# A change to a kernel

A Trainium2 kernel in Tile for eight cores. Each change is traced through the code before it is run; then its result is given, and at the end why.

## The inputs

From the reference program:

~~~python
kernel_name = 'mk_conv_seq_d2_conv_nchw512_r2_df1198'
~~~

The reference program's inputs, by name, type and shape, before any split over the cores:

~~~text
x: bfloat16 [4, 256, 32, 32]
L0_conv_wq: bfloat16 [256, 256]
L0_conv_wk: bfloat16 [256, 256]
L0_conv_wv: bfloat16 [256, 256]
L0_conv_dw_kernel: bfloat16 [768, 1, 5, 5]
L0_conv_pw_kernel: bfloat16 [768, 8, 1, 1]
L0_conv_proj_kernel: bfloat16 [256, 512, 1, 1]
L0_conv_bn_gamma: bfloat16 [256]
L0_conv_bn_beta: bfloat16 [256]
L0_conv_bn_mean: bfloat16 [256]
L0_conv_bn_var: bfloat16 [256]
L1_conv_f_w: bfloat16 [256, 256]
L1_conv_f_b: bfloat16 [256]
L1_conv_g_w: bfloat16 [256, 256]
L1_conv_g_b: bfloat16 [256]
L1_conv_h_w: bfloat16 [256, 256]
L1_conv_h_b: bfloat16 [256]
L1_conv_o_w: bfloat16 [256, 256]
L1_conv_o_b: bfloat16 [256]
~~~

## The kernel

This version passes the check below.

~~~python
import ml_dtypes
import numpy as np
from concourse import bass, mybir
from concourse.kernels.custom_comms.operand import DstId, remote_transfer
from concourse.libnrt import PhysicalAddress, get_dma_mask_from_physical, logical_to_physical_core_id
BF = mybir.dt.bfloat16
F32 = mybir.dt.float32
AF = mybir.ActivationFunctionType
ALU = mybir.AluOpType
AX = mybir.AxisListType
POOL = mybir.EngineType.Pool
G8 = [list(range(8))]
BN_EPS = 1e-5
NORM_EPS = 1e-5
ATT_EPS = 1e-15
NT = 8
NG = 4
def input_shard_spec():
    return {
        "x": (("core_a", "core_b"), None, None, None),
        "L0_conv_wk": ("hbm", None),
        "L0_conv_dw_kernel": ("hbm", None, None, None),
        "L0_conv_pw_kernel": ("hbm", None, None, None),
    }
def phys(arm, rank):
    lg = arm.logical - arm.logical % 8 + rank
    return logical_to_physical_core_id(lg, arm.node_id_4, trn_type="TRN2")
def route(arm, rank):
    ph = phys(arm, rank)
    return PhysicalAddress.from_phys(ph), get_dma_mask_from_physical(phys(arm, arm.logical % 8), ph)
def mask_to_zero(arm, rank):
    return get_dma_mask_from_physical(phys(arm, rank), phys(arm, 0))
def first_engines(mask, n):
    es = [e for e in range(16) if mask >> e & 1][:n]
    return sum(1 << e for e in es)
def const_table():
    p = np.arange(128)
    ident = np.eye(128)
    mask8 = (p[:, None] // 8 == p[None, :] // 8)
    fold = (p[:, None] % 32 == np.arange(32)[None, :])
    mask32 = ((p[:, None] % 32) // 8 == np.arange(32)[None, :] // 8)
    e = np.arange(33)
    maskb = (p[:, None, None] // 32 == np.arange(4)[None, :, None]) & ((e[None, None, :] == 32) | ((p[:, None, None] % 32) // 8 == e[None, None, :] // 8))
    rep = (p[:, None] % 32 == p[None, :] % 32)
    return np.concatenate([ident, mask8, fold, mask32, maskb.reshape(128, 132), rep], axis=1).astype(ml_dtypes.bfloat16)
def kernel(tc, ins, outs):
    nc = tc.nc
    pid = nc.partition_id()
    half = pid & 1
    with (
        tc.sbuf_pool(name="sb", bufs=1) as sb,
        tc.sbuf_pool(name="wk", bufs=2) as wkp,
        tc.psum_pool(name="pd", bufs=2) as pd,
        tc.psum_pool(name="pg", bufs=4) as pg,
        tc.manual_schedule(),
    ):
        body(tc, nc, pid, half, ins, outs[0], sb, wkp, pd, pg)
def body(tc, nc, pid, half, ins, out, sb, wkp, pd, pg):
    def T(shape, name, dt=BF):
        return sb.tile(shape, dt, name=name)
    def D2():
        return pd.tile([128, 2, 512], F32, name="d2", tag="d2")
    def B1(shape=(128, 512), dt=F32):
        return pg.tile(list(shape), dt, name="b1", tag="b1")
    mm = nc.tensor.matmul
    act = nc.scalar.activation
    V = nc.vector
    w5 = T([128, 5, 256], "w5")
    xs = T([128, 2, 1024], "xs")
    cst = T([128, 580], "cst")
    dw = T([128, 3, 25], "dw")
    pw = T([128, 3, 8], "pw")
    tab = nc.inline_tensor(const_table(), name="ctab")
    xv = ins["x"][0].rearrange("(t p) h w -> p t (h w)", p=128)
    dwv = ins["L0_conv_dw_kernel"].rearrange("(h t d) o a b -> t h d (o a b)", t=3, d=8)
    pwv = ins["L0_conv_pw_kernel"].rearrange("(h t d) i a b -> t h d (i a b)", t=3, d=8)
    nc.sync.dma_start(out=w5[:, 0:2, :], in_=ins["L0_conv_wq"].rearrange("(s p) c -> p s c", p=128))
    nc.scalar.dma_start(out=cst[:, 0:288], in_=tab[:, 0:288])
    nc.gpsimd.dma_start(out=pw[:, 1, :], in_=pwv[1])
    nc.gpsimd.dma_start(out=dw[:, 1, :], in_=dwv[1])
    nc.sync.dma_start(out=w5[:, 2, :], in_=ins["L0_conv_wk"][:, :])
    nc.scalar.dma_start(out=w5[:, 3:5, :], in_=ins["L0_conv_wv"].rearrange("(s p) c -> p s c", p=128))
    nc.sync.dma_start(out=xs[:, :, 0:512], in_=xv[:, :, 0:512])
    nc.scalar.dma_start(out=xs[:, :, 512:1024], in_=xv[:, :, 512:1024])
    for t in (2, 0):
        nc.sync.dma_start(out=pw[:, t, :], in_=pwv[t])
        nc.sync.dma_start(out=dw[:, t, :], in_=dwv[t])
    nc.scalar.preload_act_table_set("natural_log_exp_and_others")
    nc.sync.dma_start(out=cst[:, 288:580], in_=tab[:, 288:580])
    wn = {}
    for k in ("f", "g", "h", "o"):
        wn[k] = T([128, 2, 256], "w_" + k)
        nc.sync.dma_start(out=wn[k][:], in_=ins[f"L1_conv_{k}_w"].rearrange("(t p) c -> p t c", p=128))
    projn = T([128, 2, 512], "projn")
    nc.sync.dma_start(out=projn[:], in_=ins["L0_conv_proj_kernel"].rearrange("(t p) k a b -> p t (k a b)", p=128))
    vec = {}
    for k in ("L0_conv_bn_var", "L0_conv_bn_gamma", "L0_conv_bn_mean", "L0_conv_bn_beta", "L1_conv_f_b", "L1_conv_h_b", "L1_conv_o_b"):
        vec[k] = T([128, 2], "v_" + k)
        nc.sync.dma_start(out=vec[k][:], in_=ins[k].rearrange("(t p) -> p t", p=128))
    ident = cst[:, 0:128]
    mask8 = cst[:, 128:256]
    fold = cst[:, 256:288]
    mask32 = cst[:, 288:320]
    maskb = cst[:, 320:452].rearrange("p (c m) -> p c m", m=33)
    rep = cst[:, 452:580]
    eps_bn = T([128, 1], "eps_bn", F32)
    eps_at = T([128, 1], "eps_at", F32)
    warm = T([128, 512], "warm")
    V.memset(warm[:], 0.0)
    V.memset(eps_bn[:], BN_EPS)
    V.memset(eps_at[:], ATT_EPS)
    pads = [T([128, 36, 2, 18], f"pad{t}") for t in range(3)]
    W = [T([128, 6, 6, 2, 2, 32], f"W{t}") for t in range(3)]
    VT = T([128, NT, 129], "VT")
    VTc = T([128, 8, 4, 33], "VTc")
    PO = nc.gpsimd
    def clear(t, e):
        e.memset(W[t][:, 5, :, 0, :, :], 0.0)
        e.memset(W[t][:, 0, :, 1, :, :], 0.0)
        e.memset(W[t][:, :, 5, :, 0, :], 0.0)
        e.memset(W[t][:, :, 0, :, 1, :], 0.0)
        e.memset(pads[t][:, 0:2, :, :], 0.0)
        e.memset(pads[t][:, 34:36, :, :], 0.0)
        e.memset(pads[t][:, :, :, 0:1], 0.0)
        e.memset(pads[t][:, :, :, 17:18], 0.0)
    clear(1, V)
    clear(2, PO)
    wps = B1()
    for _ in range(8):
        mm(wps[:], warm[:, 0:128], warm[:], start=True, stop=True)
    pwf = T([128, 3, 16, 8], "pwf")
    pwT = T([128, 3, 32], "pwT")
    def pointwise(t):
        V.tensor_tensor(
            pwf[:, t, :, :],
            pw[:, t, :].unsqueeze(1).to_broadcast([128, 16, 8]),
            mask8.rearrange("p (g c) -> p g c", c=8),
            ALU.mult,
        )
        pwp = B1()
        mm(pwp[:, 0:32], pwf[:, t, :, :].rearrange("p g c -> p (g c)"), fold, start=True, stop=True)
        V.tensor_copy(pwT[:, t, :], pwp[:, 0:32])
    def phase(t, py, px):
        return W[t][:, py:py + 5, px:px + 5, py, px, :]
    def taps(t, engs):
        V.tensor_tensor(
            phase(t, 0, 0),
            dw[:, t, :].rearrange("p (a b) -> p a b", b=5).unsqueeze(3).to_broadcast([128, 5, 5, 32]),
            pwT[:, t, :].unsqueeze(1).unsqueeze(1).to_broadcast([128, 5, 5, 32]),
            ALU.mult,
        )
        for i, e in enumerate(engs):
            dst = phase(t, (i + 1) // 2, (i + 1) % 2)
            if e == "a":
                act(dst, phase(t, 0, 0), AF.Copy)
            elif e == "v":
                V.tensor_copy(dst, phase(t, 0, 0))
            else:
                PO.tensor_copy(dst, phase(t, 0, 0))
    qr = T([128, 1024], "qr")
    def qkv(t, engs):
        for h in range(2):
            ps = B1()
            for ct in range(2):
                mm(ps[:], WT[:, ct, t, :], xs[:, ct, h * 512:(h + 1) * 512], start=ct == 0, stop=ct == 1)
            dst = pads[t][:, 2 + 16 * h:18 + 16 * h, :, 1:17]
            src = ps[:].rearrange("p (a x b) -> p a b x", x=16, b=2)
            if engs[h] == "a":
                act(dst, src, AF.Copy)
            else:
                V.tensor_copy(dst, src)
            if t == 0:
                act(qr[:, h * 512:(h + 1) * 512], ps[:], AF.Relu)
    def conv(t, acc, lo, hi):
        for k in range(lo, hi):
            iy, ix = divmod(k, 6)
            for r in range(4):
                mm(
                    acc[r // 2][:, r % 2, 0:256],
                    W[t][32 * r:32 * r + 32, iy, ix, :, :, :].rearrange("p a b m -> p (a b m)"),
                    pads[t][32 * r:32 * r + 32, iy:iy + 31:2, ix % 2, ix // 2:ix // 2 + 16],
                    start=k == 0,
                    stop=k == 35,
                )
    pointwise(1)
    taps(1, "vvp")
    clear(0, PO)
    PO.memset(VT[:, :, 128:129], 1.0)
    PO.memset(VTc[:, :, :, 32:33], 1.0)
    WT = T([128, 2, 3, 128], "WT")
    for ct in range(2):
        tp = B1((128, 1024), BF)
        for s in range(5):
            nc.tensor.transpose(tp[:, s * 128:(s + 1) * 128], w5[:, s, ct * 128:(ct + 1) * 128], ident)
        act(
            WT[:, ct, :, :].rearrange("p t (h d) -> p t h d", d=8),
            tp[:, bass.ds(half * 256, 384)].rearrange("p (h t d) -> p t h d", t=3, d=8),
            AF.Copy,
        )
    for _ in range(3):
        mm(wps[:], warm[:, 0:128], warm[:], start=True, stop=True)
    qkv(1, "av")
    qkv(2, "aa")
    qkv(0, "aa")
    kacc = [D2(), D2()]
    conv(1, kacc, 0, 6)
    pointwise(2)
    pointwise(0)
    taps(2, "pva")
    conv(1, kacc, 6, 36)
    kc = T([128, 4, 256], "kc")
    act(kc[:, 0:2, :], kacc[0][:, :, 0:256], AF.Relu)
    V.tensor_scalar(kc[:, 2:4, :], kacc[1][:, :, 0:256], 0.0, None, ALU.max)
    KT = T([128, NT, 128], "KT")
    for n4 in range(2):
        kp, vp = B1(), B1()
        for ps, t in ((kp, 1), (vp, 2)):
            for i in range(4):
                nt = 4 * n4 + i
                for ct in range(2):
                    mm(ps[:, i * 128:(i + 1) * 128], xs[:, ct, nt * 128:(nt + 1) * 128], WT[:, ct, t, :], start=ct == 0, stop=ct == 1)
        V.tensor_scalar(KT[:, 4 * n4:4 * n4 + 4, :], kp[:].rearrange("p (i m) -> p i m", i=4), 0.0, None, ALU.max)
        act(VT[:, 4 * n4:4 * n4 + 4, 0:128], vp[:].rearrange("p (i m) -> p i m", i=4), AF.Copy)
    taps(0, "pva")
    vacc = [D2(), D2()]
    conv(2, vacc, 0, 12)
    sps = B1()
    for nt in range(NT):
        mm(sps[:, 0:129], KT[:, nt, :], VT[:, nt, :], start=nt == 0, stop=nt == NT - 1)
    Sm = T([128, 128], "Sm")
    Sk = T([128, 128], "Sk")
    ksum = T([128, 1], "ksum", F32)
    V.tensor_copy(ksum[:], sps[:, 128:129])
    V.tensor_tensor(Sm[:], sps[:, 0:128], mask8, ALU.mult)
    V.tensor_scalar(Sk[:], mask8, ksum[:], None, ALU.mult)
    conv(2, vacc, 12, 36)
    vc = T([128, 4, 256], "vc")
    act(vc[:, 0:2, :], vacc[0][:, :, 0:256], AF.Copy)
    V.tensor_copy(vc[:, 2:4, :], vacc[1][:, :, 0:256])
    raw_mine = T([128, 1024], "raw_mine")
    lnd = T([128, 1024], "lnd", F32)
    rden = T([128, 1024], "rden")
    nps = []
    for h in range(2):
        sl = slice(h * 512, (h + 1) * 512)
        dps = B1()
        mm(dps[:], Sk[:], qr[:, sl], start=True, stop=True)
        act(lnd[:, sl], dps[:], AF.Ln, bias=eps_at[:])
        act(rden[:, sl], lnd[:, sl], AF.Exp, scale=-1.0)
        nps.append(B1())
        mm(nps[h][:], Sm[:], qr[:, sl], start=True, stop=True)
        V.tensor_tensor(raw_mine[:, sl], nps[h][:], rden[:, sl], ALU.mult)
    def tokens(src, evac):
        tp = B1((128, 1024), BF)
        for r in range(4):
            for j in range(2):
                i = 2 * r + j
                nc.tensor.transpose(tp[:, i * 128:(i + 1) * 128], src[:, r, j * 128:(j + 1) * 128], ident)
        evac(tp)
    KTc = T([128, 8, 128], "KTc")
    tokens(kc, lambda tp: V.tensor_copy(KTc[:].rearrange("p i m -> p (i m)"), tp[:]))
    qacc = [D2(), D2()]
    conv(0, qacc, 0, 12)
    tokens(vc, lambda tp: V.tensor_copy(VTc[:, :, :, 0:32], tp[:].rearrange("p (i c m) -> p i c m", i=8, c=4)))
    lnv = T([128, 2], "lnv", F32)
    inv = T([128, 2], "inv", F32)
    shift = T([128, 2], "shift", F32)
    act(lnv[:], vec["L0_conv_bn_var"][:], AF.Ln, bias=eps_bn[:])
    act(inv[:], lnv[:], AF.Exp, scale=-0.5)
    V.tensor_tensor(inv[:], inv[:], vec["L0_conv_bn_gamma"][:], ALU.mult)
    V.tensor_tensor(shift[:], inv[:], vec["L0_conv_bn_mean"][:], ALU.mult)
    V.tensor_tensor(shift[:], vec["L0_conv_bn_beta"][:], shift[:], ALU.subtract)
    projs = T([128, 2, 512], "projs")
    projT = T([128, 4, 256], "projT")
    for cot in range(2):
        V.tensor_scalar(projs[:, cot, :], projn[:, cot, :], inv[:, cot:cot + 1], None, ALU.mult)
    conv(0, qacc, 12, 20)
    scp = [B1(), B1()]
    for r in range(4):
        for j in range(2):
            mm(scp[r // 2][:, (r % 2) * 132:(r % 2) * 132 + 132], KTc[:, 2 * r + j, :],
               VTc[:, 2 * r + j, :, :].rearrange("p c m -> p (c m)"), start=j == 0, stop=j == 1)
    scm = T([128, 4, 4, 33], "scm")
    for k in range(2):
        V.tensor_tensor(scm[:, 2 * k:2 * k + 2, :, :], scp[k][:, 0:264].rearrange("p (r c m) -> p r c m", r=2, c=4),
                        maskb.unsqueeze(1).to_broadcast([128, 2, 4, 33]), ALU.mult)
    conv(0, qacc, 20, 28)
    ppt = B1((128, 1024), BF)
    for cot in range(2):
        for kt in range(4):
            nc.tensor.transpose(ppt[:, kt * 256 + cot * 128:kt * 256 + cot * 128 + 128], projs[:, cot, kt * 128:(kt + 1) * 128], ident)
    act(projT[:].rearrange("p k m -> p (k m)"), ppt[:], AF.Copy)
    scf = B1()
    for c in range(4):
        mm(scf[:, 0:132], rep, scm[:, :, c, :], start=c == 0, stop=c == 3)
    Smc = T([128, 4, 32], "Smc")
    Skc = T([128, 4, 32], "Skc")
    scv = scf[:, 0:132].rearrange("p (r m) -> p r m", r=4)
    V.tensor_tensor(Skc[:], scv[:, :, 32:33].to_broadcast([128, 4, 32]), mask32.unsqueeze(1).to_broadcast([128, 4, 32]), ALU.mult)
    V.tensor_copy(Smc[:], scv[:, :, 0:32])
    conv(0, qacc, 28, 36)
    qc = T([128, 4, 256], "qc")
    act(qc[:, 0:2, :], qacc[0][:, :, 0:256], AF.Relu)
    V.tensor_scalar(qc[:, 2:4, :], qacc[1][:, :, 0:256], 0.0, None, ALU.max)
    Aw = T([128, 2, 256], "Aw")
    aps = B1()
    for ct in range(2):
        for ot in range(2):
            mm(aps[:, ct * 256:(ct + 1) * 256], wn["f"][:, ot, ct * 128:(ct + 1) * 128], wn["g"][:, ot, :], start=ot == 0, stop=ot == 1)
    V.tensor_copy(Aw[:].rearrange("p t m -> p (t m)"), aps[:])
    owT = T([128, 2, 256], "owT")
    otp = B1((128, 1024), BF)
    for cot in range(2):
        for kt in range(2):
            nc.tensor.transpose(otp[:, kt * 256 + cot * 128:kt * 256 + cot * 128 + 128], wn["o"][:, cot, kt * 128:(kt + 1) * 128], ident)
    V.tensor_copy(owT[:].rearrange("p t m -> p (t m)"), otp[:, 0:512])
    rawall = T([128, 2, 1024], "rawall")
    convall = [T([128, 2, 512], f"convall{h}") for h in range(2)]
    outb = [T([128, 8, 256], f"outb{g}") for g in range(4)]
    conv_mine = [T([128, 512], f"conv_mine{h}") for h in range(2)]
    with tc.collective(
        replica_groups=G8,
        shared_outs=[rawall[:]] + [c[:] for c in convall] + [o[:] for o in outb],
        sems=7,
    ) as cc:
        def pair_send(sem, src, dst):
            for arm in tc.SwitchCoreId([POOL], n=512):
                r = arm.logical % 8
                pa_s, ms = route(arm, r)
                pa_p, mp = route(arm, r ^ 1)
                es = first_engines(ms, 8)
                ep = first_engines(mp & ~es, 8)
                cc.remote_dma_fused([
                    remote_transfer(dst_ids=[DstId(pa_s.rid, pa_s.pnc)], dma_engine_mask=es, remote_sem=sem.sem, src=src, dst=dst[:, r % 2, :]),
                    remote_transfer(dst_ids=[DstId(pa_p.rid, pa_p.pnc)], dma_engine_mask=ep, remote_sem=sem.sem, src=src, dst=dst[:, r % 2, :]),
                ])
        pair_send(cc.sems[0], raw_mine[:], rawall)
        cc.wait_inc(cc.sems[0], 16, acquire=[rawall[:]])
        nd = [D2(), D2()]
        lnc = T([128, 2, 512], "lnc", F32)
        rdc = T([128, 2, 512], "rdc")
        for h in range(2):
            for S, o in ((Skc, 256), (Smc, 0)):
                for c in (2 * h, 2 * h + 1):
                    for r in range(4):
                        mm(nd[h][32 * r:32 * r + 32, c % 2, o:o + 256], S[32 * c:32 * c + 32, r, :], qc[32 * c:32 * c + 32, r, :], start=True, stop=True)
        def finish(h):
            act(lnc[:, h, :].rearrange("p (a b) -> p a b", a=2), nd[h][:, :, 256:512], AF.Ln, bias=eps_at[:])
            act(rdc[:, h, :], lnc[:, h, :], AF.Exp, scale=-1.0)
            V.tensor_tensor(conv_mine[h][:].rearrange("p (y x b) -> p b y x", x=16, b=2),
                            nd[h][:, :, 0:256].rearrange("p b (y x) -> p b y x", x=16),
                            rdc[:, h, :].rearrange("p (b y x) -> p b y x", b=2, x=16), ALU.mult)
            pair_send(cc.sems[1 + h], conv_mine[h][:], convall[h])
        ohT = T([128, 2, 256], "ohT")
        ohp = B1()
        for ct in range(2):
            for kt in range(2):
                mm(ohp[:, ct * 256:(ct + 1) * 256], wn["h"][:, kt, ct * 128:(ct + 1) * 128], owT[:, kt, :], start=kt == 0, stop=kt == 1)
        finish(0)
        V.tensor_copy(ohT[:].rearrange("p t m -> p (t m)"), ohp[:])
        svp = B1()
        for t in range(2):
            for kt in range(2):
                mm(svp[:, t:t + 1], wn["g"][:, kt, t * 128:(t + 1) * 128], vec["L1_conv_f_b"][:, kt:kt + 1], start=kt == 0, stop=kt == 1)
        for t in range(2):
            for kt in range(2):
                mm(svp[:, 2 + t:3 + t], owT[:, kt, t * 128:(t + 1) * 128], vec["L1_conv_h_b"][:, kt:kt + 1], start=kt == 0, stop=kt == 1)
        gfb = T([128, 2], "gfb", F32)
        obias = T([128, 2], "obias", F32)
        V.tensor_copy(gfb[:], svp[:, 0:2])
        V.tensor_tensor(obias[:], svp[:, 2:4], vec["L1_conv_o_b"][:], ALU.add)
        finish(1)
        for h in range(2):
            cc.wait_inc(cc.sems[1 + h], 16, acquire=[convall[h][:]])
        y = T([128, 2, 1024], "y")
        st = T([128, 2, 2, 6], "st", F32)
        mv = T([128, 2, 2], "mv", F32)
        rstd = T([128, 2], "rstd", F32)
        nmu = T([128, 2], "nmu")
        yp = [[B1(), B1()], [B1(), B1()]]
        def rows(ap, h):
            return ap.rearrange("p (y b x) -> p y b x", b=2, x=32)[:, :, h, :]
        for h in range(2):
            for cot in range(2):
                cs = slice(cot * 128, (cot + 1) * 128)
                mm(yp[h][cot][:], ident, rows(xs[:, cot, :], h), start=True, stop=False)
                for j in range(2):
                    mm(yp[h][cot][:], projT[:, j, cs], rows(rawall[:, j, :], h), start=False, stop=False)
        for h in range(2):
            for cot in range(2):
                cs = slice(cot * 128, (cot + 1) * 128)
                for j in range(2):
                    mm(yp[h][cot][:], projT[:, 2 + j, cs], convall[h][:, j, :], start=False, stop=j == 1)
                act(rows(y[:, cot, :], h), yp[h][cot][:].rearrange("p (y x) -> p y x", x=32), AF.Identity, bias=shift[:, cot:cot + 1])
                V.bn_stats(st[:, cot, h, :], yp[h][cot][:])
        for cot in range(2):
            V.bn_aggr(mv[:, cot, :], st[:, cot, :, :].rearrange("p a b -> p (a b)"))
        act(rstd[:], mv[:, :, 1], AF.Ln, bias=eps_bn[:])
        act(rstd[:], rstd[:], AF.Exp, scale=-0.5)
        V.tensor_tensor(mv[:, :, 0], mv[:, :, 0], shift[:], ALU.add)
        V.tensor_tensor(nmu[:], mv[:, :, 0], rstd[:], ALU.mult)
        As = T([128, 2, 256], "As")
        for ct in range(2):
            V.tensor_scalar(As[:, ct, :], Aw[:, ct, :], rstd[:, ct:ct + 1], None, ALU.mult)
        yob = T([128, 2, 512], "yob")
        for t in range(2):
            PO.tensor_scalar(yob[:, t, :], y[:, t, bass.ds(half * 512, 512)], obias[:, t:t + 1], None, ALU.add)
        ZT = T([128, NT, 256], "ZT")
        def values(n2):
            zp = B1()
            for i in range(2):
                nt = 2 * n2 + i
                for ct in range(2):
                    mm(zp[:, i * 256:(i + 1) * 256], y[:, ct, nt * 128:(nt + 1) * 128], ohT[:, ct, :], start=ct == 0, stop=ct == 1)
            act(ZT[:, 2 * n2:2 * n2 + 2, :].rearrange("p i m -> p (i m)"), zp[:], AF.Copy)
        for n2 in range(4):
            values(n2)
        bps = B1()
        U = T([128, 2, 512], "U")
        bb = T([128, 2], "bb", F32)
        bbr = T([128, 2], "bbr", F32)
        for t in range(2):
            for ct in range(2):
                mm(bps[:, t:t + 1], Aw[:, ct, t * 128:(t + 1) * 128], nmu[:, ct:ct + 1], start=ct == 0, stop=ct == 1)
        V.tensor_tensor(bb[:], gfb[:], bps[:, 0:2], ALU.subtract)
        V.tensor_tensor(bbr[:], bb[:], rstd[:], ALU.mult)
        ups = [B1(), B1()]
        for t in range(2):
            for ct in range(2):
                mm(ups[t][:], As[:, ct, t * 128:(t + 1) * 128], y[:, ct, bass.ds(half * 512, 512)], start=ct == 0, stop=ct == 1)
        for k in range(2):
            ks = slice(k * 256, (k + 1) * 256)
            act(U[:, 0, ks], ups[0][:, ks], AF.Identity, bias=bbr[:, 0:1], scale=rstd[:, 0:1])
            V.tensor_scalar(U[:, 1, ks], ups[1][:, ks], bb[:, 1:2], rstd[:, 1:2], ALU.add, ALU.mult)
        def energy(g):
            ep = D2()
            for h in range(2):
                for ct in range(2):
                    mm(ep[:, h, :], U[:, ct, g * 128:(g + 1) * 128], y[:, ct, h * 512:(h + 1) * 512], start=ct == 0, stop=ct == 1)
            mx = wkp.tile([128, 2], F32, name="mx")
            nmx = wkp.tile([128, 1], F32, name="nmx")
            for h in range(2):
                V.tensor_reduce(mx[:, h:h + 1], ep[:, h, :], AX.X, ALU.max)
            V.tensor_reduce(nmx[:], mx[:], AX.X, ALU.max, negate=True)
            P = wkp.tile([128, 1024], BF, name="P")
            ss = wkp.tile([128, 1], F32, name="ss")
            act(P[:], ep[:].rearrange("p a b -> p (a b)"), AF.Exp, bias=nmx[:], accum_out=ss[:])
            return P, ss
        def weights(P, ss):
            V.reciprocal(ss[:], ss[:])
            V.tensor_scalar(P[:], P[:], ss[:], None, ALU.mult)
            ptp = B1((128, 1024), BF)
            PT = wkp.tile([128, 1024], BF, name="PT")
            for nt in range(NT):
                nc.tensor.transpose(ptp[:, nt * 128:(nt + 1) * 128], P[:, nt * 128:(nt + 1) * 128], ident)
            V.tensor_copy(PT[:, 0:512], ptp[:, 0:512])
            act(PT[:, 512:1024], ptp[:, 512:1024], AF.Copy)
            return PT
        fps = {}
        def result(g, PT):
            q = g // 2
            if g % 2 == 0:
                fps[q] = [B1(), B1()]
            for t in range(2):
                fp = fps[q][t]
                for nt in range(NT):
                    mm(fp[:, (g % 2) * 128:(g % 2) * 128 + 128], ZT[:, nt, t * 128:(t + 1) * 128], PT[:, nt * 128:(nt + 1) * 128], start=nt == 0, stop=nt == NT - 1)
                if g % 2:
                    send(q, t, fp)
        def send(q, t, fp):
            i = 2 * q + t
            res = T([128, 256], f"res{i}")
            V.tensor_tensor(res[:], fp[:, 0:256], yob[:, t, q * 256:(q + 1) * 256], ALU.add)
            for arm in tc.SwitchCoreId([POOL], n=512):
                r = arm.logical % 8
                pa, m = route(arm, 0)
                cc.remote_dma_fused([remote_transfer(dst_ids=[DstId(pa.rid, pa.pnc)], dma_engine_mask=m, remote_sem=cc.sems[3 + i].sem,
                                                     src=res[:], dst=outb[i][:, r, :])])
                if r == 0:
                    cc.wait_inc(cc.sems[3 + i], sum(bin(mask_to_zero(arm, k)).count("1") for k in range(8)), acquire=[outb[i][:]])
        e0 = energy(0)
        e1 = energy(1)
        p0 = weights(*e0)
        e2 = energy(2)
        p1 = weights(*e1)
        e3 = energy(3)
        result(0, p0)
        result(1, p1)
        p2 = weights(*e2)
        result(2, p2)
        p3 = weights(*e3)
        result(3, p3)
    ov = out.rearrange("b (t p) h w -> p b t (h w)", p=128)
    with tc.If(pid == 0):
        for q in range(2):
            for t in range(2):
                for jj in range(2):
                    eng = nc.sync if jj == 0 else nc.scalar
                    eng.dma_start(
                        out=ov[:, :, t, jj * 512 + q * 256:jj * 512 + q * 256 + 256],
                        in_=outb[2 * q + t][:].rearrange("p (b j) m -> p b j m", j=2)[:, :, jj, :],
                    )
~~~

## The check

Each version is built for the chip and then run in the instruction-level simulator with its race detector on. The run must end, and the outputs must be finite and agree with the reference within bounds. A version can fail by a data race, a semaphore race, a deadlock, NaN or inf, wrong values, a read of memory that it has not written, or a refusal by the build. The simulator fills memory that was never written with NaN and refuses most reads of bytes that still belong to an earlier tile. Tile gives a tile its slot at its first write; tiles of one tag take their slots in the order in which the code first writes them, while other ready work may be reordered; a deadlock over slots is found when the kernel is built.

## Change 1, to the kernel above

~~~diff
--- before.py
+++ after.py
@@ -30,6 +30,9 @@
     return PhysicalAddress.from_phys(ph), get_dma_mask_from_physical(phys(arm, arm.logical % 8), ph)
 def mask_to_zero(arm, rank):
     return get_dma_mask_from_physical(phys(arm, rank), phys(arm, 0))
+def halves(mask):
+    es = [1 << e for e in range(16) if mask >> e & 1]
+    return [sum(es[:len(es) // 2]), sum(es[len(es) // 2:])]
 def first_engines(mask, n):
     es = [e for e in range(16) if mask >> e & 1][:n]
     return sum(1 << e for e in es)
@@ -203,11 +206,11 @@
     qkv(2, "aa")
     qkv(0, "aa")
     kacc = [D2(), D2()]
-    conv(1, kacc, 0, 6)
+    conv(1, kacc, 0, 18)
     pointwise(2)
     pointwise(0)
     taps(2, "pva")
-    conv(1, kacc, 6, 36)
+    conv(1, kacc, 18, 36)
     kc = T([128, 4, 256], "kc")
     act(kc[:, 0:2, :], kacc[0][:, :, 0:256], AF.Relu)
     V.tensor_scalar(kc[:, 2:4, :], kacc[1][:, :, 0:256], 0.0, None, ALU.max)
@@ -316,12 +319,12 @@
     V.tensor_copy(owT[:].rearrange("p t m -> p (t m)"), otp[:, 0:512])
     rawall = T([128, 2, 1024], "rawall")
     convall = [T([128, 2, 512], f"convall{h}") for h in range(2)]
-    outb = [T([128, 8, 256], f"outb{g}") for g in range(4)]
+    outb = [T([128, 2, 4, 256], f"outb{g}") for g in range(4)]
     conv_mine = [T([128, 512], f"conv_mine{h}") for h in range(2)]
     with tc.collective(
         replica_groups=G8,
         shared_outs=[rawall[:]] + [c[:] for c in convall] + [o[:] for o in outb],
-        sems=7,
+        sems=8,
     ) as cc:
         def pair_send(sem, src, dst):
             for arm in tc.SwitchCoreId([POOL], n=512):
@@ -351,6 +354,22 @@
                             nd[h][:, :, 0:256].rearrange("p b (y x) -> p b y x", x=16),
                             rdc[:, h, :].rearrange("p (b y x) -> p b y x", b=2, x=16), ALU.mult)
             pair_send(cc.sems[1 + h], conv_mine[h][:], convall[h])
+        y = T([128, 2, 1024], "y")
+        st = T([128, 2, 2, 6], "st", F32)
+        mv = T([128, 2, 2], "mv", F32)
+        rstd = T([128, 2], "rstd", F32)
+        nmu = T([128, 2], "nmu")
+        yp = [[], []]
+        def rows(ap, h):
+            return ap.rearrange("p (y b x) -> p y b x", b=2, x=32)[:, :, h, :]
+        def plain(h):
+            for cot in range(2):
+                yp[h].append(B1())
+                cs = slice(cot * 128, (cot + 1) * 128)
+                mm(yp[h][cot][:], ident, rows(xs[:, cot, :], h), start=True, stop=False)
+                for j in range(2):
+                    mm(yp[h][cot][:], projT[:, j, cs], rows(rawall[:, j, :], h), start=False, stop=False)
+        plain(0)
         ohT = T([128, 2, 256], "ohT")
         ohp = B1()
         for ct in range(2):
@@ -370,31 +389,18 @@
         V.tensor_copy(gfb[:], svp[:, 0:2])
         V.tensor_tensor(obias[:], svp[:, 2:4], vec["L1_conv_o_b"][:], ALU.add)
         finish(1)
+        plain(1)
         for h in range(2):
             cc.wait_inc(cc.sems[1 + h], 16, acquire=[convall[h][:]])
-        y = T([128, 2, 1024], "y")
-        st = T([128, 2, 2, 6], "st", F32)
-        mv = T([128, 2, 2], "mv", F32)
-        rstd = T([128, 2], "rstd", F32)
-        nmu = T([128, 2], "nmu")
-        yp = [[B1(), B1()], [B1(), B1()]]
-        def rows(ap, h):
-            return ap.rearrange("p (y b x) -> p y b x", b=2, x=32)[:, :, h, :]
-        for h in range(2):
-            for cot in range(2):
-                cs = slice(cot * 128, (cot + 1) * 128)
-                mm(yp[h][cot][:], ident, rows(xs[:, cot, :], h), start=True, stop=False)
-                for j in range(2):
-                    mm(yp[h][cot][:], projT[:, j, cs], rows(rawall[:, j, :], h), start=False, stop=False)
         for h in range(2):
             for cot in range(2):
                 cs = slice(cot * 128, (cot + 1) * 128)
                 for j in range(2):
                     mm(yp[h][cot][:], projT[:, 2 + j, cs], convall[h][:, j, :], start=False, stop=j == 1)
+                V.bn_stats(st[:, cot, h, :], yp[h][cot][:])
                 act(rows(y[:, cot, :], h), yp[h][cot][:].rearrange("p (y x) -> p y x", x=32), AF.Identity, bias=shift[:, cot:cot + 1])
-                V.bn_stats(st[:, cot, h, :], yp[h][cot][:])
-        for cot in range(2):
-            V.bn_aggr(mv[:, cot, :], st[:, cot, :, :].rearrange("p a b -> p (a b)"))
+                if h:
+                    V.bn_aggr(mv[:, cot, :], st[:, cot, :, :].rearrange("p a b -> p (a b)"))
         act(rstd[:], mv[:, :, 1], AF.Ln, bias=eps_bn[:])
         act(rstd[:], rstd[:], AF.Exp, scale=-0.5)
         V.tensor_tensor(mv[:, :, 0], mv[:, :, 0], shift[:], ALU.add)
@@ -402,9 +408,11 @@
         As = T([128, 2, 256], "As")
         for ct in range(2):
             V.tensor_scalar(As[:, ct, :], Aw[:, ct, :], rstd[:, ct:ct + 1], None, ALU.mult)
+        def own(t):
+            return y[:, t, :].rearrange("p (g j m) -> p g (j m)", g=4, j=2)[:, :, bass.ds(half * 128, 128)]
         yob = T([128, 2, 512], "yob")
         for t in range(2):
-            PO.tensor_scalar(yob[:, t, :], y[:, t, bass.ds(half * 512, 512)], obias[:, t:t + 1], None, ALU.add)
+            PO.tensor_scalar(yob[:, t, :].rearrange("p (g m) -> p g m", g=4), own(t), obias[:, t:t + 1], None, ALU.add)
         ZT = T([128, NT, 256], "ZT")
         def values(n2):
             zp = B1()
@@ -413,8 +421,8 @@
                 for ct in range(2):
                     mm(zp[:, i * 256:(i + 1) * 256], y[:, ct, nt * 128:(nt + 1) * 128], ohT[:, ct, :], start=ct == 0, stop=ct == 1)
             act(ZT[:, 2 * n2:2 * n2 + 2, :].rearrange("p i m -> p (i m)"), zp[:], AF.Copy)
-        for n2 in range(4):
-            values(n2)
+        values(0)
+        values(1)
         bps = B1()
         U = T([128, 2, 512], "U")
         bb = T([128, 2], "bb", F32)
@@ -427,7 +435,7 @@
         ups = [B1(), B1()]
         for t in range(2):
             for ct in range(2):
-                mm(ups[t][:], As[:, ct, t * 128:(t + 1) * 128], y[:, ct, bass.ds(half * 512, 512)], start=ct == 0, stop=ct == 1)
+                mm(ups[t][:], As[:, ct, t * 128:(t + 1) * 128], own(ct), start=ct == 0, stop=ct == 1)
         for k in range(2):
             ks = slice(k * 256, (k + 1) * 256)
             act(U[:, 0, ks], ups[0][:, ks], AF.Identity, bias=bbr[:, 0:1], scale=rstd[:, 0:1])
@@ -437,66 +445,76 @@
             for h in range(2):
                 for ct in range(2):
                     mm(ep[:, h, :], U[:, ct, g * 128:(g + 1) * 128], y[:, ct, h * 512:(h + 1) * 512], start=ct == 0, stop=ct == 1)
-            mx = wkp.tile([128, 2], F32, name="mx")
             nmx = wkp.tile([128, 1], F32, name="nmx")
-            for h in range(2):
-                V.tensor_reduce(mx[:, h:h + 1], ep[:, h, :], AX.X, ALU.max)
-            V.tensor_reduce(nmx[:], mx[:], AX.X, ALU.max, negate=True)
+            if g in (0, 3):
+                mx = wkp.tile([128, 2], F32, name="mx")
+                for h in range(2):
+                    V.tensor_reduce(mx[:, h:h + 1], ep[:, h, :], AX.X, ALU.max)
+                V.tensor_reduce(nmx[:], mx[:], AX.X, ALU.max, negate=True)
+            else:
+                V.tensor_reduce(nmx[:], ep[:], AX.XY, ALU.max, negate=True)
             P = wkp.tile([128, 1024], BF, name="P")
             ss = wkp.tile([128, 1], F32, name="ss")
             act(P[:], ep[:].rearrange("p a b -> p (a b)"), AF.Exp, bias=nmx[:], accum_out=ss[:])
             return P, ss
-        def weights(P, ss):
+        def normalise(P, ss):
             V.reciprocal(ss[:], ss[:])
             V.tensor_scalar(P[:], P[:], ss[:], None, ALU.mult)
+        def transpose(P, ss, e):
             ptp = B1((128, 1024), BF)
             PT = wkp.tile([128, 1024], BF, name="PT")
             for nt in range(NT):
                 nc.tensor.transpose(ptp[:, nt * 128:(nt + 1) * 128], P[:, nt * 128:(nt + 1) * 128], ident)
-            V.tensor_copy(PT[:, 0:512], ptp[:, 0:512])
-            act(PT[:, 512:1024], ptp[:, 512:1024], AF.Copy)
+            if e == "v":
+                V.tensor_copy(PT[:], ptp[:])
+            else:
+                act(PT[:], ptp[:], AF.Copy)
             return PT
-        fps = {}
         def result(g, PT):
-            q = g // 2
-            if g % 2 == 0:
-                fps[q] = [B1(), B1()]
+            res = T([128, 2, 128], f"res{g}")
+            fp = [B1(), B1()] if g == 3 else [B1()] * 2
             for t in range(2):
-                fp = fps[q][t]
+                f = fp[t][:, t * 128:(t + 1) * 128]
                 for nt in range(NT):
-                    mm(fp[:, (g % 2) * 128:(g % 2) * 128 + 128], ZT[:, nt, t * 128:(t + 1) * 128], PT[:, nt * 128:(nt + 1) * 128], start=nt == 0, stop=nt == NT - 1)
-                if g % 2:
-                    send(q, t, fp)
-        def send(q, t, fp):
-            i = 2 * q + t
-            res = T([128, 256], f"res{i}")
-            V.tensor_tensor(res[:], fp[:, 0:256], yob[:, t, q * 256:(q + 1) * 256], ALU.add)
+                    mm(f, ZT[:, nt, t * 128:(t + 1) * 128], PT[:, nt * 128:(nt + 1) * 128], start=nt == 0, stop=nt == NT - 1)
+                if g == 3:
+                    V.tensor_tensor(res[:, t, :], f, yob[:, t, g * 128:(g + 1) * 128], ALU.add)
+                    send(3 + t, g, res, [t])
+            if g < 3:
+                V.tensor_tensor(res[:], fp[0][:, 0:256].rearrange("p (t m) -> p t m", t=2), yob[:, :, g * 128:(g + 1) * 128], ALU.add)
+                send(g, g, res, [0, 1])
+        def send(i, g, res, ts):
             for arm in tc.SwitchCoreId([POOL], n=512):
                 r = arm.logical % 8
                 pa, m = route(arm, 0)
-                cc.remote_dma_fused([remote_transfer(dst_ids=[DstId(pa.rid, pa.pnc)], dma_engine_mask=m, remote_sem=cc.sems[3 + i].sem,
-                                                     src=res[:], dst=outb[i][:, r, :])])
+                ms = [m] if len(ts) == 1 else halves(m)
+                cc.remote_dma_fused([
+                    remote_transfer(dst_ids=[DstId(pa.rid, pa.pnc)], dma_engine_mask=k, remote_sem=cc.sems[3 + i].sem, src=res[:, t, :],
+                                    dst=outb[g][:, t, r // 2, r % 2 * 128:r % 2 * 128 + 128])
+                    for t, k in zip(ts, ms)
+                ])
                 if r == 0:
-                    cc.wait_inc(cc.sems[3 + i], sum(bin(mask_to_zero(arm, k)).count("1") for k in range(8)), acquire=[outb[i][:]])
+                    cc.wait_inc(cc.sems[3 + i], sum(bin(mask_to_zero(arm, k)).count("1") for k in range(8)), acquire=[outb[g][:, ts[0]:ts[-1] + 1, :, :]])
         e0 = energy(0)
         e1 = energy(1)
-        p0 = weights(*e0)
+        values(2)
+        values(3)
+        normalise(*e0)
+        p0 = transpose(*e0, "v")
+        normalise(*e1)
         e2 = energy(2)
-        p1 = weights(*e1)
+        p1 = transpose(*e1, "a")
         e3 = energy(3)
         result(0, p0)
+        normalise(*e2)
+        p2 = transpose(*e2, "a")
         result(1, p1)
-        p2 = weights(*e2)
+        normalise(*e3)
+        p3 = transpose(*e3, "v")
         result(2, p2)
-        p3 = weights(*e3)
         result(3, p3)
-    ov = out.rearrange("b (t p) h w -> p b t (h w)", p=128)
+    ov = out.rearrange("b (t p) h w -> p t b (h w)", p=128)
     with tc.If(pid == 0):
-        for q in range(2):
+        for g in range(NG):
             for t in range(2):
-                for jj in range(2):
-                    eng = nc.sync if jj == 0 else nc.scalar
-                    eng.dma_start(
-                        out=ov[:, :, t, jj * 512 + q * 256:jj * 512 + q * 256 + 256],
-                        in_=outb[2 * q + t][:].rearrange("p (b j) m -> p b j m", j=2)[:, :, jj, :],
-                    )
+                nc.sync.dma_start(out=ov[:, t, :, g * 256:(g + 1) * 256], in_=outb[g][:, t, :, :])
~~~

### Trace

1. Diff, hunk by hunk.
- `halves` splits an engine mask into two disjoint masks.
- The `conv(1, ...)` split moves from 6 to 18 of 36 taps. It touches `kacc`, `W[1]`, `pads[1]`.
- `outb` becomes `[128, 2, 4, 256]`, and the collective takes 8 semaphores.
- `plain(h)` issues the identity and raw projection matmuls early, half 0 before `ohp` and half 1 after `finish(1)`. It uses tag `b1`.
- `bn_stats` moves ahead of the Identity `act`; `bn_aggr` moves into the loop.
- `own(t)` changes which tokens a core owns. `yob` and `ups` use it.
- `values(2)` and `values(3)` move after two energies.
- `energy` reduces over `AX.XY` for g = 1, 2.
- `weights` splits into `normalise` and `transpose`; `PT` is evacuated by one engine.
- `result` and `send` work per g; the final DMAs are redrawn.

2. The conv split. `start=k == 0` and `stop=k == 35` depend on k alone, so ranges 0..17 and 18..35 still make one group per accumulator region. `pointwise(2)` merely comes later on the PE queue, and nothing in conv(1) reads `W[2]`. This closes.

3. Does `plain(0)` read `rawall` before the peer's bytes land? `cc.wait_inc(cc.sems[0], 16, acquire=[rawall[:]])` stands earlier in the code, before `nd`. Two senders with 8 engines each give 16. `xs`, `projT` and `ident` are complete earlier. The read follows its acquire.

4. Can the early `yp` tiles exhaust tag `b1` (4 slots, one bank each)? First writes run yp00, yp01, ohp, svp, yp10, yp11. The first four can fill all slots once the older tiles leave. yp10 needs ohp released by `V.tensor_copy(ohT...)`; yp11 needs svp released by the `gfb` copy and the `obias` add. All three precede `plain(1)` in code, and none depends on `yp`. The `finish(0)` multiply ahead of the ohT copy on VectorE needs `nd[0]`, whose matmuls were issued before `plain(0)`. No cycle arises.

5. Do open groups in `yp` suffer from other `start=True` matmuls? By the Trainium skill's PSUM page, `first_mm` clears bits over one 2 KiB bank and the written quadrants. Each `yp` tile is a full bank of its own, while ohp, svp and `nd` occupy others. The closing matmuls with `convall` add onto set bits. `stop=j == 1` ends each group.

6. Statistics order. `bn_stats` and `act` both read `yp[h][cot]` from two engines; Tile tracks same-bank pairs, so swapping them changes only which goes first. At h = 1, cot = 0, `st[:, 0, 0]` and `st[:, 0, 1]` are both written before `bn_aggr`; cot = 1 likewise.

7. `own(t)`: 1024 = 4·2·128, viewed `[128, 4, 256]`, then `ds(half * 128, 128)` gives `[128, 4, 128]`, at most element 255 of 256. The `yob` view is `[128, 4, 128]`. The matmul moves 4·128 = 512 columns into a 512-column bank; its operand has partition dim 0 and two free dims, like conv's pad operand. The Pool instruction touches only SBUF: `yob`, `y`, `obias`.

8. Token bookkeeping. Column g·128+m of `U` and `yob` is now token g·256 + half·128 + m. `result(g)` adds `yob[:, :, g*128:(g+1)*128]`. Its destination is `outb[g][:, t, r // 2, r % 2 * 128 ...]`: for r = 5, g = 2, batch 2, columns 128..255, hence tokens 640..767. The store writes `ov[:, t, :, 512:768]` from `[128, 4, 256]`, so column 128 lands at token 640. For r = 0, g = 0 it is tokens 0..127; for r = 7, g = 3, tokens 896..1023 of batch 3. All agree.

9. `energy`: `ep[:]` is `[128, 2, 512]`, and reducing both free axes gives one value for `nmx` `[128, 1]`, negated, fp32. That equals the maximum of two half maxima. A read across two banks is permitted by the Trainium skill's advanced page, and the Exp already reads the same range. `mx` is written for g = 0 and 3 only, and read only there.

10. Work slots, two per tag. P2 takes P0's slot: `transpose(*e0, "v")` precedes `energy(2)`. P3 takes P1's: `transpose(*e1, "a")` precedes `energy(3)`. `ss` leaves after `normalise`; those of e0 and e1 precede `energy(2)`. PT2 needs PT0 free, and `result(0, p0)` stands before `transpose(*e2, ...)`. PT3 needs `result(1, p1)`, which precedes too. D2: e2 needs e0's Exp finished, which does not depend on e2.

11. `b1` at the end: zp0, zp1, bps, ups0, ups1, zp2, zp3, ptp0, ptp1, fp0, ptp2, fp1, ptp3, fp2, fp3a, fp3b. Each predecessor four places back has its last reader coded before the new first write: fp1 (after ptp2) follows the tile ptp0 by four, and ptp0's copy is earlier; fp3b follows ptp3 by three and fp1 by four, and fp1's add is earlier. `ZT` needs zp3's copy before `result(0)`, and it is there.

12. One tile for two groups: `[B1()] * 2` gives the same bank, columns 0..127 and 128..255. Group t = 0 finishes all 8 matmuls before t = 1 starts. The second start clears bits but not data, and nothing accumulates onto the first again. At g = 3, two banks let the first add run while the second group is written.

13. Semaphores. g = 0, 1, 2 use sems 3, 4, 5; g = 3 uses 6 and 7. Eight in all, each used for one round. For g < 3 the masks satisfy popcount(a)+popcount(b) = popcount(m), so the sum over eight cores equals the coded wait. For g = 3 each t sends with the whole m on its own semaphore. Could `wait_inc` be met by part of the data? The target is the full total of that semaphore, so no.

14. Could `halves` yield an empty mask? Only if m has one engine. `get_dma_mask_from_physical` is not printed; nothing shown says so, and `pair_send` needs eight disjoint engines towards two nearby cores. The two masks are disjoint, as in `pair_send`. Both sides of each transfer are `[128, 128]` bf16.

15. `res` bytes: `send(6)` reads `res[:, 0, :]` while the next add writes `res[:, 1, :]`, disjoint bytes. For g < 3 the add covers both t before sending. The acquires cover `ts[0]:ts[-1] + 1`, so the stores for outb[3] t = 0 and t = 1 are each covered. Tile sizes of `outb` (4096 bytes per partition) and `res` (512) are unchanged.

16. Weighing. No certain fault appears. The riskiest new access is core 0's store of `outb[g]` after a split send; it is closed by `cc.wait_inc(cc.sems[3 + i], sum(...), acquire=[outb[g][:, ts[0]:ts[-1] + 1, :, :]])`. What remains is the unseen mask width and the builder's treatment of `AX.XY`. A pass is forecast.

Verdict before the run: it passes the check (chance of passing: 84 in 100).

### Result

The version passed the check.

## Why change 1 passed

A near version was refused by the build:

~~~text
AssertionError: expected contiguous dims after the partition dim: ap=[[2048, 128], [1024, 2], [1, 128]]
~~~

From that version to this one:

~~~diff
--- before.py
+++ after.py
@@ -31,4 +31,7 @@
 def mask_to_zero(arm, rank):
     return get_dma_mask_from_physical(phys(arm, rank), phys(arm, 0))
+def halves(mask):
+    es = [1 << e for e in range(16) if mask >> e & 1]
+    return [sum(es[:len(es) // 2]), sum(es[len(es) // 2:])]
 def first_engines(mask, n):
     es = [e for e in range(16) if mask >> e & 1][:n]
@@ -477,16 +480,20 @@
                 if g == 3:
                     V.tensor_tensor(res[:, t, :], f, yob[:, t, g * 128:(g + 1) * 128], ALU.add)
-                    send(3 + t, g, res[:, t, :], lambda b, j: outb[g][:, t, b, j * 128:(j + 1) * 128], outb[g][:, t, :, :])
+                    send(3 + t, g, res, [t])
             if g < 3:
                 V.tensor_tensor(res[:], fp[0][:, 0:256].rearrange("p (t m) -> p t m", t=2), yob[:, :, g * 128:(g + 1) * 128], ALU.add)
-                send(g, g, res[:], lambda b, j: outb[g][:, :, b, j * 128:(j + 1) * 128], outb[g][:])
-        def send(i, g, src, dst, whole):
+                send(g, g, res, [0, 1])
+        def send(i, g, res, ts):
             for arm in tc.SwitchCoreId([POOL], n=512):
                 r = arm.logical % 8
                 pa, m = route(arm, 0)
-                cc.remote_dma_fused([remote_transfer(dst_ids=[DstId(pa.rid, pa.pnc)], dma_engine_mask=m, remote_sem=cc.sems[3 + i].sem,
-                                                     src=src, dst=dst(r // 2, r % 2))])
+                ms = [m] if len(ts) == 1 else halves(m)
+                cc.remote_dma_fused([
+                    remote_transfer(dst_ids=[DstId(pa.rid, pa.pnc)], dma_engine_mask=k, remote_sem=cc.sems[3 + i].sem, src=res[:, t, :],
+                                    dst=outb[g][:, t, r // 2, r % 2 * 128:r % 2 * 128 + 128])
+                    for t, k in zip(ts, ms)
+                ])
                 if r == 0:
-                    cc.wait_inc(cc.sems[3 + i], sum(bin(mask_to_zero(arm, k)).count("1") for k in range(8)), acquire=[whole])
+                    cc.wait_inc(cc.sems[3 + i], sum(bin(mask_to_zero(arm, k)).count("1") for k in range(8)), acquire=[outb[g][:, ts[0]:ts[-1] + 1, :, :]])
         e0 = energy(0)
         e1 = energy(1)
~~~

The easiest place to break was the result send. With `outb` as `[128, 2, 4, 256]`, one partition row is 2·4·256 = 2048 elements and t steps 4·256 = 1024. For g < 3 the near version sent both t in one transfer to `outb[g][:, :, b, j * 128:(j + 1) * 128]`, whose pattern is 128 partitions of step 2048, 2 of step 1024 and 128 of step 1. That is the message's `ap=[[2048, 128], [1024, 2], [1, 128]]`. The two 128-element runs lie 1024 apart, so they do not merge, and the build refused. The source `res[:]` was not the obstacle: its two runs of 128 adjoin.

The rule, contiguous dims after the partition dim, comes from the message. This version lists one transfer per t, with `src=res[:, t, :]` and `dst=outb[g][:, t, r // 2, r % 2 * 128:r % 2 * 128 + 128]`. Each has a single run of 128.

The count still closes. `halves(m)` cuts the mask into disjoint parts whose bits add up to those of m, so the sum of `mask_to_zero` counts over eight cores stays the right total. The `acquire` covers both t planes before core 0 stores them. The simulator pass settles nothing about the chip.

The trace in hindsight. The forecast was right, but the deciding risk was not examined: step 14 gives both sides as "[128, 128] bf16" without asking whether a remote operand must be contiguous, which is why the send is split. Step 13 soundly closed the count across the split masks.

Step 15 is false in "`send(6)` reads `res[:, 0, :]`": the call is `send(3 + t, ...)` with t = 0, so i is 3, and 6 is the semaphore index 3 + i. Its conclusion about disjoint bytes stands.

Step 14 left the mask width open and step 16 the builder's treatment of `AX.XY`; both rested on unprinted lines. The pass settles that the build and the simulator accept them here.

To carry over. When a buffer shared by remote transfers is given a new layout, write out the access pattern of each transfer's source and destination and check that the dims after the partition form one contiguous run; if a transfer is split over engine masks, recount the semaphore total.
